# A change to a kernel

A Trainium2 kernel in Tile. Each change is traced through the code before it is run; then its result is given, and at the end why.

## The inputs

From the reference program:

~~~python
kernel_name = 'mk_adj_resnorm_d2_adj_256_572df4'
def setup_inputs(seed: int = 0):
    np.random.seed(seed)
    _w = jnp.asarray
    def _rec_inputs():
        import jax
        import jax.numpy as jnp
        _gk = jax.random.key(seed)
        x = -0.0002928 + 1 * jax.random.normal(jax.random.fold_in(_gk, 1), (16, 1024, 256), jnp.float32)
        _a = jax.random.bernoulli(jax.random.fold_in(_gk, 2), 0.015625, (1024, 1024))
        _a = jnp.logical_or(_a, jnp.swapaxes(_a, -1, -2))
        _a = jnp.logical_or(_a, jnp.eye(1024, dtype=bool))
        _af = _a.astype(jnp.float32)
        _af = _af * jax.random.uniform(jax.random.fold_in(_gk, 3), (1024, 1024), jnp.float32, 0.05, 5.06092)
        adj = _af
        return x, adj
    x, adj = _rec_inputs()
    def _L0_gnn_setup():
        import jax, jax.numpy as jnp
        import numpy as np
        HEADS = 4
        key = jax.random.key(seed)
        k1, k2, k3 = jax.random.split(key, 3)
        B, N, C = (16, 1024, 256)
        x = jax.random.normal(k1, (B, N, C), dtype=jnp.float32)
        para = jnp.ones((1, C, 32, 32), dtype=jnp.float32)
        adj = jax.random.normal(k2, (N, N), dtype=jnp.float32)
        kv_w = jax.random.normal(k3, (C, 2 * C), dtype=jnp.float32) * 0.02
        return {'x': x, 'para': para, 'adj': adj, 'kv_w': kv_w}
    _L0_gnn_all = _L0_gnn_setup()
    _L0_gnn_in = {k: v for k, v in _L0_gnn_all.items() if k in ('para', 'kv_w', )}
    del _L0_gnn_all
    def _L1_gnn_setup():
        import jax, jax.numpy as jnp
        import numpy as np
        N = 6890
        B = 32
        IN_DIM = 256
        HID_DIM = 128
        def _make_adj(key):
            a = jax.random.uniform(key, (N, N), dtype=jnp.float32)
            a = (a < 0.001).astype(jnp.float32)
            a = jnp.maximum(a, a.T)
            deg = jnp.sum(a, axis=1, keepdims=True)
            return a / jnp.maximum(deg, 1.0)
        def _graph_conv(x, adj, w_loop, w_neigh, b):
            loop = jnp.einsum('bnd,dh->bnh', x, w_loop)
            neigh = jnp.einsum('nm,bmh->bnh', adj, jnp.einsum('bnd,dh->bnh', x, w_neigh))
            return loop + neigh + b
        key = jax.random.key(seed)
        k = jax.random.split(key, 8)
        s1 = 1.0 / np.sqrt(IN_DIM)
        s2 = 1.0 / np.sqrt(HID_DIM)
        return {'x': jax.random.normal(k[0], (B, N, IN_DIM), dtype=jnp.float32), 'adj': _make_adj(k[1]), 'w1_loop': jax.random.normal(k[2], (IN_DIM, HID_DIM), dtype=jnp.float32) * s1, 'w1_neigh': jax.random.normal(k[3], (IN_DIM, HID_DIM), dtype=jnp.float32) * s1, 'b1': jnp.zeros((HID_DIM,), dtype=jnp.float32), 'w2_loop': jax.random.normal(k[4], (HID_DIM, IN_DIM), dtype=jnp.float32) * s2, 'w2_neigh': jax.random.normal(k[5], (HID_DIM, IN_DIM), dtype=jnp.float32) * s2, 'b2': jnp.zeros((IN_DIM,), dtype=jnp.float32)}
    _L1_gnn_all = _L1_gnn_setup()
    _L1_gnn_in = {k: v for k, v in _L1_gnn_all.items() if k in ('w1_loop', 'w1_neigh', 'b1', 'w2_loop', 'w2_neigh', 'b2', )}
    del _L1_gnn_all
    return {
        "x": x,
        "adj": adj,
        "L0_gnn_para": _L0_gnn_in["para"],
        "L0_gnn_kv_w": _L0_gnn_in["kv_w"],
        "L1_gnn_w1_loop": _L1_gnn_in["w1_loop"],
        "L1_gnn_w1_neigh": _L1_gnn_in["w1_neigh"],
        "L1_gnn_b1": _L1_gnn_in["b1"],
        "L1_gnn_w2_loop": _L1_gnn_in["w2_loop"],
        "L1_gnn_w2_neigh": _L1_gnn_in["w2_neigh"],
        "L1_gnn_b2": _L1_gnn_in["b2"],
    }
~~~

## The kernel

This version passes the check below. Parts that the changes do not touch are left out, as marked.

~~~python
import math
from contextlib import ExitStack
import concourse.bass as bass
import concourse.tile as tile
from concourse import mybir
from concourse.bass import ts
from concourse.masks import make_identity
from concourse._compat import with_exitstack
F32 = mybir.dt.float32
I32 = mybir.dt.int32
AF = mybir.ActivationFunctionType
ALU = mybir.AluOpType
# ... lines 13 to 28 left out
):
    nc = tc.nc
    B, N, C = x.shape
    P = 128
    NT = N // P
    NC = C // P
    HEADS = 4
    HD = C // HEADS
    HID = w1_loop.shape[1]
    FB = 512
    NJ = N // FB
# ... lines 40 to 45 left out
    ROWS = 31
    S = 32
    NB = N // S
    LIFT = 32.0
    UNITS = [(pair, j) for pair in range(NC) for j in range(NJ)]
    Q = P // S
    const = ctx.enter_context(tc.tile_pool(name="const", bufs=1))
    xpool = ctx.enter_context(tc.tile_pool(name="xpool", bufs=3))
    work = ctx.enter_context(tc.tile_pool(name="work", bufs=1))
    small = ctx.enter_context(tc.tile_pool(name="small", bufs=4))
    psum = ctx.enter_context(tc.tile_pool(name="psum", bufs=2, space=bass.MemoryType.PSUM))
    dram = ctx.enter_context(tc.tile_pool(name="dram", bufs=2, space=bass.MemoryType.DRAM))
    def big_psum(name):
        return psum.tile([P, N], F32, tag="big", name=name, bufs=3)
    def half_psum(name):
        return big_psum(name)[:, 0:FB]
    def bank_psum(name):
        return psum.tile([P, FB], F32, tag="bank", name=name, bufs=2)
    def load_x(b, name):
        xb = xpool.tile([P, NT, C], F32, tag="x", name=f"x_{name}")
        nc.sync.dma_start(out=xb, in_=x[b].rearrange("(t p) c -> p t c", p=P))
        return xb
    def row_tile(name):
        return work.tile([P, N], F32, tag="row", name=name, bufs=ROWS)
    def load_blocked(b, name):
        tiles = []
        for cc in range(NC):
            t = row_tile(f"xB_{name}_{cc}")
            for a in range(Q):
                c0 = cc * P + a * S
                nc.sync.dma_start(
                    out=t[a * S:(a + 1) * S, :].rearrange("k (bn r) -> k bn r", r=S),
                    in_=x[b, :, c0:c0 + S].rearrange("(bn k) r -> k bn r", k=S))
            tiles.append(t)
        return tiles
    x_first = xpool.tile([P, NT, C], F32, tag="x", name="x_0")
    kvw_sb = const.tile([P, NC, 2 * C], F32, name="kvw_sb")
# ... lines 83 to 85 left out
    for eng, cols in (nc.scalar, slice(0, C)), (nc.sync, slice(C, 2 * C)):
        eng.dma_start(out=kvw_sb[:, :, cols], in_=kv_w[:, cols].rearrange("(cc p) f -> p cc f", p=P))
    w1l_sb = const.tile([P, NC, HID], F32, name="w1l_sb")
    w1n_sb = const.tile([P, NC, HID], F32, name="w1n_sb")
    w2l_sb = const.tile([HID, C], F32, name="w2l_sb")
    w2n_sb = const.tile([HID, C], F32, name="w2n_sb")
    b1_sb = const.tile([HID, 1], F32, name="b1_sb")
    b2_sb = const.tile([P, C], F32, name="b2_sb")
    kv_sums = dram.tile([P, N], F32, tag="kv_sums", name="kv_sums", bufs=1)
    def sum_kv_weights():
        t = row_tile("kv_sums")
# ... lines 97 to 104 left out
    def load_weights():
# ... lines 106 to 110 left out
        nc.sync.dma_start(out=b2_sb, in_=b2.rearrange("(o f) -> o f", o=1).to_broadcast([P, C]))
# ... lines 112 to 115 left out
    ident = const.tile([P, P], F32, name="ident")
    make_identity(nc, ident)
    neg_half = const.tile([P, NB], F32, name="neg_half")
    nc.gpsimd.memset(neg_half, -0.5)
    ones_sb = const.tile([P, 1], F32, name="ones_sb")
    nc.gpsimd.memset(ones_sb, 1.0)
    fold = const.tile([P, Q, S], F32, name="fold")
# ... lines 123 to 128 stand in the diff
    far_adj = {n: dram.tile([2, P, N], F32, tag=f"adj_{n}", name=f"adjT_{n}", bufs=1)
               for n in (*QUARTERS.values(), 1, 2, 3, 4)}
    def fetch(n, name):
        rows = []
        for h in range(2):
            rows.append(row_tile(f"adj_{n}_{name}_{h}"))
            nc.sync.dma_start(out=rows[h], in_=far_adj[n][h])
        return rows
# ... lines 137 to 141 left out
    def fetch_quarters(name, ready=None):
        return {ij: (ready or {}).get(n) or fetch(n, name) for ij, n in QUARTERS.items()}
    def adj_block(i, j, k, quarters):
        return of_rows(quarters[i, j], k)
    def adj_sums(quarters, k):
        w11, w12, w21, w22 = (of_rows(quarters[ij], k) for ij in QUARTERS)
        t13, t24 = (row_tile(f"adjT_{n}_{k}") for n in (13, 24))
        t = {1: t13[:, 0:FB], 3: t13[:, FB:N], 2: t24[:, 0:FB], 4: t24[:, FB:N]}
# ... lines 150 to 155 left out
    def adj_blocked(mt):
        t = row_tile(f"adjB_{mt}")
        for a in range(Q):
            nc.sync.dma_start(
                out=t[a * S:(a + 1) * S, :].rearrange("k (bn r) -> k bn r", r=S),
                in_=adj[:, mt * P + a * S:mt * P + (a + 1) * S].rearrange("(bn k) r -> k bn r", k=S))
        return t
    def channel_major(blocked, name):
        dst = work.tile([P, NC, N], F32, tag="xT", name=name, bufs=2)
        for cc in range(NC):
            nc.vector.transpose(dst[:, cc, :], blocked[cc])
# ... lines 167 to 173 stand in the diff
                for cc in range(NC):
                    nc.tensor.transpose(pts[j][cc][:, ts(t - j * TJ, P)], xb[:, t, ts(cc, P)], ident)
            for cc in range(NC):
                (nc.vector.tensor_copy if cc else nc.scalar.copy)(xT[:, cc, ts(j, FB)], pts[j][cc])
# ... lines 178 to 184 stand in the diff
        for t in range(NT):
            nc.tensor.transpose(pc[:, ts(t, P)], c_col[:, t:t + 1].to_broadcast([P, P]), ident)
        c_row = work.tile([P, N], F32, tag="c_row", name="c_row_0")
        nc.scalar.copy(c_row, pc)
        return c_row
    def fold_sums(part, name, psum_tile=bank_psum):
        pm = psum_tile(f"{name}_ps")
        nc.tensor.matmul(pm[:, 0:NB], fold.rearrange("p a k -> p (a k)"), part[:, 0, :], start=True, stop=True)
# ... lines 193 to 210 stand in the diff
            nc.vector.bn_stats(st, xb[:, t, :])
            nc.vector.bn_aggr(mv[:, t, :], st)
    def reciprocal_deviation(mv, name, eps, count=NT):
        rstd = small.tile([P, NT], F32, tag="rstd", name=f"rstd_{name}", bufs=2)[:, 0:count]
        nc.vector.tensor_scalar_add(rstd, mv[:, :, 1], eps)
        nc.gpsimd.tensor_tensor(rstd, rstd, neg_half[:, 0:count], ALU.pow)
        return rstd
    def normalize(mv, rstd, xb, count=NT):
        for t in range(count):
            nc.vector.tensor_scalar(xb[:, t, :], xb[:, t, :], mv[:, t, 0:1], rstd[:, t:t + 1],
                                    op0=ALU.subtract, op1=ALU.mult)
    def layernorm(xb, name):
        mv = small.tile([P, NT, 2], F32, tag="mv", name=f"mv_{name}", bufs=2)
        statistics(mv, xb, range(NT), name)
        normalize(mv, reciprocal_deviation(mv, name, EPS), xb)
    def by_node(t):
        return t.rearrange("p (bn r) -> p bn r", r=S)
    class BlockedNorm:
        def __init__(self, xB, sums, name):
            self.xB, self.sums, self.name = xB, sums, name
        def mean(self):
            mean = small.tile([P, NB], F32, tag="mean", name=f"mean1_{self.name}", bufs=2)
            nc.vector.tensor_scalar_mul(mean, fold_sums(self.sums, f"sum1_{self.name}"), 1.0 / C)
            for cc in range(NC):
                x_cc = by_node(self.xB[cc])
                nc.vector.tensor_sub(x_cc, x_cc, mean.unsqueeze(2).to_broadcast([P, NB, S]))
        def squares(self):
            self.sq = [row_tile(f"sq_{self.name}_{cc}") for cc in range(NC)]
            for cc in range(NC):
                nc.scalar.activation(self.sq[cc], self.xB[cc], AF.Square)
        def sum_squares(self):
            self.part = small.tile([P, NC, NB], F32, tag="part", name=f"sq_part_{self.name}", bufs=2)
            for cc in range(NC):
                nc.vector.tensor_reduce(self.part[:, cc, :], by_node(self.sq[cc]), AX.X, ALU.add)
            join(self.part)
        def variance(self):
            self.rstd = small.tile([P, NB], F32, tag="rstd1", name=f"rstd1_{self.name}", bufs=2)
            nc.vector.tensor_scalar(self.rstd, fold_sums(self.part, f"sum2_{self.name}", half_psum), 1.0 / C, EPS,
                                    op0=ALU.mult, op1=ALU.add)
            nc.gpsimd.tensor_tensor(self.rstd, self.rstd, neg_half, ALU.pow)
        def scale(self):
            for cc in range(NC):
                x_cc = by_node(self.xB[cc])
                nc.vector.tensor_mul(x_cc, x_cc, self.rstd.unsqueeze(2).to_broadcast([P, NB, S]))
        def spread(self):
            self.x1T = channel_major(self.xB, f"x1T_{self.name}")
            self.nodes = nodes = dram.tile([N, C], F32, tag="x1d", name=f"x1d_{self.name}", bufs=3)
            for cc in range(NC):
                for a in range(Q):
                    c0 = cc * P + a * S
                    nc.sync.dma_start(out=nodes[:, c0:c0 + S].rearrange("(bn k) r -> k bn r", k=S),
                                      in_=by_node(self.xB[cc][a * S:(a + 1) * S, :]))
    def keys(b, xT, between=lambda: None):
        kT = work.tile([P, NC, N], F32, tag="kT", name=f"kT_{b}")
        for kb in range(NC):
            pk = big_psum(f"k_ps_{b}_{kb}")
            for j in range(NJ):
# ... lines 268 to 274 left out
    def value_group(b, v, xT, g, copy):
        per = FB // C
        pv = bank_psum(f"v_ps_{b}_{g}")
        for i in range(per):
            for cc in range(NC):
                nc.tensor.matmul(pv[:, ts(i, C)], xT[:, cc, ts(g * per + i, P)], kvw_sb[:, cc, C:2 * C],
                                 start=(cc == 0), stop=(cc == NC - 1))
        copy(v[:, g * per:(g + 1) * per, :], pv.rearrange("p (i c) -> p i c", c=C))
    def values(b, xT, copy=nc.scalar.copy, groups=NT * C // FB):
        v = work.tile([P, NT, C], F32, tag="v", name=f"v_{b}")
# ... lines 285 to 287 left out
    class KeysValues:
        def __init__(self, b, xT):
            self.b, self.xT = b, xT
        def sums(self):
            w11, w12, w21, w22 = (self.xT[:, cc, ts(j, FB)] for cc in range(NC) for j in range(NJ))
            t13, t24 = (row_tile(f"K_{self.b}_{k}") for k in range(2))
            t1, t3, t2, t4 = t13[:, 0:FB], t13[:, FB:N], t24[:, 0:FB], t24[:, FB:N]
# ... lines 295 to 299 left out
        def load(self):
            t = row_tile(f"kv_sums_{self.b}")
            nc.sync.dma_start(out=t, in_=kv_sums)
            self.a = []
            for k in range(2):
                a11, a21, a12, a22 = (kvw_sb[:, cc, ts(2 * k + kb, P)] for cc in range(NC) for kb in range(NC))
                s1, s2, s3, s4 = (t[:, ts(4 * k + n, P)] for n in range(4))
                self.a.append({1: a11, 2: a12, 3: s4, 4: a22, 5: s1, 6: s2, 7: s3})
        def key(self, n, dst, again=False):
            nc.tensor.matmul(dst, self.a[0][n], self.w[n], start=not again, stop=True, skip_group_check=again)
        def value(self, n, dst, again=False):
            for t in range(TJ):
                nc.tensor.matmul(dst[:, ts(t, P)], self.w[n][:, ts(t, P)], self.a[1][n],
                                 start=not again and t == 0, stop=True, skip_group_check=again or t > 0)
        def run(self, between=lambda: None, later=lambda: None):
            b = self.b
            kT = work.tile([P, NC, N], F32, tag="kT", name=f"kT_{b}")
            v = work.tile([P, NT, C], F32, tag="v", name=f"v_{b}")
            def copies(name):
                s12, s34 = (row_tile(f"{name}snap_{b}_{k}") for k in range(2))
                return s12[:, 0:FB], s12[:, FB:N], s34[:, 0:FB], s34[:, FB:N]
# ... lines 321 to 326 left out
            copy, add = nc.scalar.copy, nc.vector.tensor_add
# ... lines 328 to 334 left out
            add(kT[:, 0, 0:FB], p1, k_next)
            self.value(2, v_next)
            add(block(0, 0), tiles(y1), tiles(v_next))
# ... lines 338 to 352 left out
            add(kT[:, 1, FB:N], u3, p7)
            add(block(1, 1), tiles(z3), tiles(y7))
            self.key(3, k_first, again=True)
            copy(kT[:, 0, FB:N], k_first)
# ... lines 357 to 359 left out
            add(kT[:, 1, 0:FB], u1, k_next)
            self.value(4, v_next, again=True)
            add(block(1, 0), tiles(z1), tiles(v_next))
            return kT, v
    class Queries:
        def __init__(self, b, xb):
            self.b, self.xb = b, xb
            self.wg, self.adj = {}, {}
            self.pg = None
        def load(self, t):
            self.adj[t] = row_tile(f"adj_{self.b}_{t}")
            nc.sync.dma_start(out=self.adj[t], in_=adj[t * P:(t + 1) * P, :])
        def load_para(self):
            self.para = []
            for cb in range(NC):
                self.para.append(row_tile(f"para_{self.b}_{cb}"))
                nc.sync.dma_start(out=self.para[cb],
                                  in_=para[:, cb * P:(cb + 1) * P].rearrange("o p a b -> (o p) (a b)"))
        def weigh(self, t):
            self.likeness(t)
            self.times_adj(t)
# ... lines 381 to 387 stand in the diff
            nc.vector.scalar_tensor_tensor(wg, wg, 1.0, self.adj.pop(t), op0=ALU.add, op1=ALU.mult)
        def step(self, t):
            if t == 0:
                self.pg = [big_psum(f"g_ps_{self.b}_{cb}") for cb in range(NC)]
            wg = self.wg.pop(t)
            for cb in range(NC):
                for j in range(NJ):
                    nc.tensor.matmul(self.pg[cb][:, ts(j, FB)], self.xb[:, t, ts(cb, P)], wg[:, ts(j, FB)],
                                     start=(t == 0), stop=(t == NT - 1))
        def end(self):
            qT = work.tile([P, NC, N], F32, tag="qT", name=f"qT_{self.b}")
            for cb in range(NC):
                nc.vector.tensor_mul(qT[:, cb, :], self.pg[cb], self.para[cb])
                nc.scalar.activation(qT[:, cb, :], qT[:, cb, :], AF.Relu, scale=QSCALE)
            return qT
    class FastQueries(Queries):
        def __init__(self, b, xb):
            super().__init__(b, xb)
            self.T = {}
        def block(self, i, j):
            return self.xb[:, j * TJ:(j + 1) * TJ, ts(i, P)]
        def left(self, eng):
            s12, s34 = (row_tile(f"S_{self.b}_{k}").rearrange("p (s t c) -> p s t c", s=2, c=P) for k in range(2))
# ... lines 411 to 414 left out
            self.S = [s12[:, 0], s12[:, 1], s34[:, 0], s34[:, 1]]
        def right(self, k):
            lo, hi = self.wg[k], self.wg[TJ + k]
            h0, h1 = ts(0, FB), ts(1, FB)
            t12 = row_tile(f"T_{self.b}_{k}")
            if k % 2 == 0:
                self.t4 = row_tile(f"T4_{self.b}_{k}")
# ... lines 422 to 427 left out
        def pair(self, k):
# ... lines 429 to 431 left out
        def step(self, k, halfway=None, at=7):
# ... lines 433 to 437 left out
            lo, hi = self.wg.pop(k), self.wg.pop(TJ + k)
            t12, t4 = self.T.pop(k)
            h0, h1 = ts(0, FB), ts(1, FB)
            terms = {1: (self.block(0, 0), lo[:, h0]), 2: (self.block(0, 1), hi[:, h0]), 3: (self.S[3], hi[:, h1]),
                     4: (self.block(1, 1), t4), 5: (self.S[0], t12[:, h0]), 6: (self.S[1], t12[:, h1]),
                     7: (self.S[2], lo[:, h1])}
# ... lines 444 to 448 left out
        def end(self, between, aside):
            qT = work.tile([P, NC, N], F32, tag="qT", name=f"qT_{self.b}")
            u = row_tile(f"U_{self.b}")
            h0, h1 = ts(0, FB), ts(1, FB)
            p = self.p
            add = nc.vector.tensor_add
            p1 = row_tile(f"P1_{self.b}")[:, h0]
            nc.scalar.copy(p1, p[1])
            aside()
            add(u[:, h0], p1, p[6])
            add(qT[:, 0, h0], p1, p[2])
            add(u[:, h1], u[:, h0], p[7])
            add(qT[:, 1, h0], u[:, h1], p[4])
            between()
            add(qT[:, 1, h1], u[:, h1], p[5])
            add(u[:, h0], u[:, h0], p[5])
            add(qT[:, 0, h1], u[:, h0], p[3])
            self.qT = qT
            return qT
        def scale(self):
            for cb in range(NC):
                nc.vector.tensor_mul(self.qT[:, cb, :], self.qT[:, cb, :], self.para[cb])
                nc.scalar.activation(self.qT[:, cb, :], self.qT[:, cb, :], AF.Relu, scale=QSCALE)
    class Attention:
        def __init__(self, b, xB, qT, kT, v):
            self.b, self.xB, self.qT, self.kT, self.v = b, xB, qT, kT, v
# ... lines 475 to 481 stand in the diff
                name = f"s_{b}_{u}_{mt}"
                split = first is not None and (first + mt) % 4 == 2
                if split:
                    halves = [bank_psum(f"{name}_{s}") for s in range(2)]
                else:
                    ps = big_psum(name)
                    halves = [ps[:, ts(s, FB)] for s in range(2)]
                for s in range(2):
                    rows = slice(s * HD, (s + 1) * HD)
                    nc.tensor.matmul(halves[s], self.kT[rows, pair, ts(mt, P)], self.qT[rows, pair, ts(j, FB)],
                                     start=True, stop=True)
                pr = row_tile(f"pr_{b}_{u}_{mt}")
                if split:
                    for s in range(2):
                        nc.scalar.activation(pr[:, ts(s, FB)], halves[s], AF.Exp)
# ... lines 497 to 516 stand in the diff
            prs = self.pr.pop(u)
            for mt in range(NT):
                for s in range(2):
                    nc.tensor.matmul(pav[s * HD:(s + 1) * HD, :],
                                     self.v[:, mt, pair * P + s * HD:pair * P + (s + 1) * HD],
                                     prs[mt][:, ts(s, FB)], start=(mt == 0), stop=(mt == NT - 1))
            self.o[u] = pav
            if turned:
                self.turn(u)
        def turn(self, u):
            name, pav = f"o_{self.b}_{u}", self.o[u]
            self.o[u] = work.tile([P, FB], F32, tag="o", name=name) if u % 2 else row_tile(name)[:, 0:FB]
            nc.vector.transpose(self.o[u], pav)
        def add(self, *units):
            b, half = self.b, FB // S
            u0, n = units[0], len(units)
            pd = bank_psum(f"den_ps_{b}_{u0}")
            den = pd[:, 0:2 * half * n]
            part = [self.parts.pop(u) for u in units][0]
            nc.tensor.matmul(den, fold.rearrange("p a k -> p (a k)"),
                             part[:, u0 % 2:u0 % 2 + n, :].rearrange("p u k -> p (u k)"), start=True, stop=True)
            den = den.rearrange("p (u s h) -> p u s h", u=n, s=2)
            rden = self.rden[:, u0 * half:(u0 + n) * half].rearrange("p (u h) -> p u h", u=n)
            for s in range(2):
                rows = slice(s * HD, (s + 1) * HD)
                nc.vector.reciprocal(rden[rows], den[rows, :, s, :])
            for k, u in enumerate(units):
                pair, j = UNITS[u]
                o = by_node(self.o.pop(u))
                nc.vector.tensor_mul(o, o, rden[:, k, :].unsqueeze(2).to_broadcast([P, half, S]))
                dst = by_node(self.xB[pair][:, ts(j, FB)])
                nc.vector.tensor_add(dst, dst, o)
                nc.vector.tensor_reduce(self.sums[:, pair, ts(j, half)], dst, AX.X, ALU.add)
            if u == len(UNITS) - 1:
                join(self.sums)
        def watch(self):
# ... lines 553 to 555 left out
    def safe_attention(b, xb, qT, kT, v):
        for pair in range(NC):
            for j in range(NJ):
                pav = bank_psum(f"zav_{b}_{pair}_{j}")
                den = small.tile([P, TJ, 2], F32, tag="den", name=f"zden_{b}_{pair}_{j}", bufs=2)
                for s in range(2):
                    rows = slice(s * HD, (s + 1) * HD)
                    probs = []
                    for i in range(TJ):
                        t = j * TJ + i
                        ps = big_psum(f"zs_{b}_{pair}_{t}_{s}")
                        for mj in range(NJ):
                            nc.tensor.matmul(ps[:, ts(mj, FB)], qT[rows, pair, ts(t, P)],
                                             kT[rows, pair, ts(mj, FB)], start=True, stop=True)
                        nmax = small.tile([P, 1], F32, tag="nmax", name=f"znmax_{b}_{pair}_{t}_{s}")
                        nc.vector.tensor_reduce(nmax, ps, AX.X, ALU.max, negate=True)
                        pr = row_tile(f"zpr_{b}_{pair}_{t}_{s}")
                        nc.scalar.activation(pr, ps, AF.Exp, bias=nmax, accum_out=den[:, i, s:s + 1])
                        probs.append(pr)
                    for mt in range(NT):
                        pt = big_psum(f"zpT_ps_{b}_{pair}_{j}_{s}_{mt}")
                        for i in range(TJ):
                            nc.tensor.transpose(pt[:, ts(i, P)], probs[i][:, ts(mt, P)], ident)
                        pT = work.tile([P, FB], F32, tag="row", name=f"zpT_{b}_{pair}_{j}_{s}_{mt}", bufs=ROWS)
                        nc.vector.tensor_copy(pT, pt[:, 0:FB])
                        nc.tensor.matmul(pav[rows, :], v[:, mt, pair * P + s * HD:pair * P + (s + 1) * HD], pT,
                                         start=(mt == 0), stop=(mt == NT - 1))
                oT = row_tile(f"zoT_{b}_{pair}_{j}")[:, 0:FB]
                nc.scalar.copy(oT, pav)
                rden = small.tile([P, TJ, 2], F32, tag="zrden", name=f"zrden_{b}_{pair}_{j}", bufs=2)
                nc.vector.reciprocal(rden, den)
                po = bank_psum(f"zo_ps_{b}_{pair}_{j}")
                for i in range(TJ):
                    nc.tensor.transpose(po[:, ts(i, P)], oT[:, ts(i, P)], ident)
                for i in range(TJ):
                    t = j * TJ + i
                    for s in range(2):
                        cols = slice(pair * P + s * HD, pair * P + (s + 1) * HD)
                        nc.vector.scalar_tensor_tensor(
                            xb[:, t, cols], po[:, i * P + s * HD:i * P + (s + 1) * HD], rden[:, i, s:s + 1],
                            xb[:, t, cols], op0=ALU.mult, op1=ALU.add)
    def blocked_of(xb, name):
        tiles = []
        for cc in range(NC):
            t = row_tile(f"x1B_{name}_{cc}")
            dst = t.rearrange("p (t i r) -> p t i r", i=Q, r=S)
            for i in range(Q):
                for a in range(Q):
                    c0 = cc * P + a * S
                    nc.sync.dma_start(out=dst[a * S:(a + 1) * S, :, i, :], in_=xb[i * S:(i + 1) * S, :, c0:c0 + S])
            tiles.append(t)
        return tiles
    class GraphConv:
        def __init__(self, b, xT, nodes=None, x=None):
            self.b, self.xT, self.nodes, self.x = b, xT, nodes, x
        def load_x(self):
            self.x = xpool.tile([P, NT, C], F32, tag="x", name=f"x1_{self.b}")
            nc.sync.dma_start(out=self.x, in_=self.nodes.rearrange("(t p) c -> p t c", p=P))
        def inner(self):
# ... lines 615 to 620 left out
            self.t1 = row_tile(f"t1_{b}").rearrange("p (t f) -> p t f", f=HID)
# ... lines 622 to 626 left out
        def relu(self, j, src):
            if j == 0:
                self.h1T = row_tile(f"h1T_{self.b}")
            nc.scalar.activation(self.h1T[:, ts(j, FB)], src, AF.Relu, bias=b1_sb, scale=1.0 / LIFT)
        def first(self, quarters, between=None):
            for j in range(NJ):
                ph = half_psum(f"h1_ps_{self.b}_{j}")
                self.loop(ph, j, start=True)
                for mt in range(NT):
                    if (j, mt) == (0, TJ) and between:
                        between()
                    nc.tensor.matmul(ph, self.t1[:, mt, :], adj_block(mt // TJ, j, mt % TJ, quarters),
                                     start=False, stop=(mt == NT - 1))
                self.relu(j, ph)
        def turn_blocks(self):
            h1B = row_tile(f"h1B_{self.b}")
            nc.vector.transpose(h1B, self.h1T)
            self.h1d = dram.tile([N, HID], F32, tag="h1d", name=f"h1d_{self.b}", bufs=2)
# ... lines 645 to 651 left out
        def turn(self, j):
            if j == 0:
                self.h1 = row_tile(f"h1_{self.b}")
            pt = half_psum(f"h1n_ps_{self.b}_{j}")
            for i in range(TJ):
                nc.tensor.transpose(pt[:, ts(i, P)], self.h1T[:, ts(j * TJ + i, P)], ident)
            nc.scalar.copy(self.h1[:, ts(j, FB)], pt)
# ... lines 659 to 697 left out
        def finish_aside(self, dst):
            shift = small.tile([P, NT], F32, tag="shift", name=f"shift_{self.b}", bufs=1)
            nc.vector.scalar_tensor_tensor(shift, self.mv[:, :, 0], -1.0, self.rstd, op0=ALU.mult, op1=ALU.mult)
            for t in range(NT):
                nc.scalar.activation(self.x[:, t, :], self.x[:, t, :], AF.Identity, bias=shift[:, t:t + 1],
                                     scale=self.rstd[:, t:t + 1])
            nc.sync.dma_start(out=dst.rearrange("(t p) c -> p t c", p=P), in_=self.x)
        def ending(self, dst, quarters, aside):
            per = FB // C
            parts, banks = [], {}
            def leave(g, mv, rstd, aside=True):
                rows = self.x[:, g * per:(g + 1) * per, :]
                if aside:
# ... lines 711 to 713 left out
                    for i in range(per):
                        nc.scalar.activation(rows[:, i, :], rows[:, i, :], AF.Identity, bias=shift[:, i:i + 1],
                                             scale=rstd[:, i:i + 1])
# ... lines 717 to 742 left out
    class Joined:
        def __init__(self, c1, c2):
            self.c1, self.c2, self.b = c1, c2, c1.b
            self.far = {}
        def fetch(self, *names):
            for n in names:
                self.far[n] = fetch(n, self.b)
        def left(self, eng):
            t1 = [self.c1.t1[:, j * TJ:(j + 1) * TJ, :] for j in range(2)]
            h1 = [self.c2.h1[:, ts(j, FB)].rearrange("p (t f) -> p t f", f=HID) for j in range(2)]
            s12, s34 = (row_tile(f"R_{self.b}_{k}").rearrange("p (s t f) -> p s t f", s=2, f=HID) for k in range(2))
# ... lines 754 to 758 left out
        def product(self, n, dst, start=False, again=False):
            rows = self.far[{1: "00", 2: "10", 3: "11", 4: 4, 5: 1, 6: 2, 7: 3}[n]]
            for k in range(TJ):
                nc.tensor.matmul(dst, self.x[n][:, k, :], of_rows(rows, k),
                                 start=(start and k == 0), stop=(k == TJ - 1), skip_group_check=again)
        def run(self, between=None):
            c1, c2, b = self.c1, self.c2, self.b
            between = between or {}
            def turn_to(n):
                for f in between.get(n, ()):
                    f()
            first, third, second = (half_psum(f"hu_ps_{b}_{i}") for i in range(3))
            s12, s34 = (row_tile(f"snap_{b}_{k}") for k in range(2))
            p1, u1, u3, p7 = s12[:, 0:FB], s12[:, FB:N], s34[:, 0:FB], s34[:, FB:N]
            c1.loop(third, 0, start=True)
            self.product(1, first, start=True)
            nc.scalar.copy(p1, first)
            turn_to(1)
            self.product(2, third)
            nc.vector.tensor_add(p1, p1, third)
            turn_to(2)
            self.product(6, first, again=True)
            nc.scalar.copy(u1, first)
            c1.relu(0, p1)
            turn_to(6)
            self.product(7, second, start=True)
            nc.scalar.copy(p7, second)
            turn_to(7)
            self.product(5, first, again=True)
            nc.scalar.copy(u3, first)
            turn_to(5)
            self.product(4, second, again=True)
            c2.uT = row_tile(f"uT_{c2.b}")
            nc.vector.tensor_add(c2.uT[:, 0:FB], u1, second)
            nc.gpsimd.tensor_add(c2.uT[:, FB:N], u3, p7)
            turn_to(4)
            c1.loop(first, 1, again=True)
            self.product(3, first, again=True)
            c1.relu(1, first)
            turn_to(3)
    def run():
        idle = bank_psum("idle")
        for _ in range(16):
            nc.tensor.transpose(idle[:, 0:P], ident, ident)
        xT, c_col = prepare_first(x_first)
# ... lines 804 to 809 left out
        tiles = {mt: adj_blocked(mt) for mt in (0, TJ, 1)}
        load_weights()
        def first_weights():
            q.c_row, q.c_col = first_row(c_col), c_col
# ... lines 814 to 820 left out
        xb = load_x(1, "1")
        quarters = {ij: [] for ij in QUARTERS}
        def turn_adj(mts):
            for mt in mts:
                i, k = mt // TJ, mt % TJ
                src = tiles.pop(mt)
                for j in range(NJ):
                    if k % 2 == 0:
                        quarters[i, j].append(row_tile(f"adjT_{i}{j}_{k // 2}"))
# ... lines 830 to 844 left out
        for b in range(B):
            more = b + 1 < B
            att = Attention(b, xB, qT, kT, v)
            c1, c2, c3 = (convs.get(b - k) for k in (1, 2, 3))
            both = Joined(c1, c2) if c2 else None
            if c1 and more:
                xb, blocked = coming
            if c2:
                c2.load_h1()
            if more:
                q = (FastQueries if c1 else Queries)(b + 1, xb)
            def load_next():
                nonlocal coming
                if b + 2 < B:
                    coming = load_x(b + 2, str(b + 2)), load_blocked(b + 2, str(b + 2))
# ... lines 860 to 863 left out
            def two_units(pair, before_first=lambda: None, before_second=lambda: None):
                u = NJ * pair
                att.outputs(u, half_psum, turned=False)
                before_first()
                att.turn(u)
                att.outputs(u + 1, turned=False)
                before_second()
                att.turn(u + 1)
            if more and not c1:
                for u in range(len(UNITS)):
                    att.scores(u)
                    if u:
                        att.add(u - 1)
                    att.outputs(u)
                    if u == 2:
                        for t in range(3):
# ... lines 880 to 891 stand in the diff
                att.add(0)
                att.outputs(1)
                for t in (0, TJ):
                    q.load(t)
                c1.inner()
                q.left(nc.gpsimd)
# ... lines 898 to 901 left out
                c1.first(quarters, lambda: (att.add(1), adj_sums(quarters, 1), adj_sums(quarters, 2), weigh_first()))
                c1.turn_blocks()
                att.scores(2)
                att.outputs(2)
# ... lines 906 to 909 left out
                att.scores(3)
                for t in (2, TJ + 2, 3, TJ + 3):
                    q.load(t)
                for t in (2, TJ + 2, 3, TJ + 3):
                    q.likeness(t)
                q.right(1)
# ... lines 916 to 934 stand in the diff
                          2: (lambda: att.add(0, 1),),
                          6: (lambda: q.likeness(0), lambda: c3 and c3.moments()),
                          7: (lambda: q.likeness(TJ),),
                          5: (weigh_first,),
                          4: (lambda: c3 and c3.finish(out[b - 3]),)})
                c2.last()
                c1.turn_blocks()
                att.both_scores(1)
# ... lines 943 to 946 left out
                    q.likeness(t)
                def weigh_second():
                    q.times_adj(1)
                    q.times_adj(TJ + 1)
                    q.right(1)
                two_units(1, before_second=weigh_second)
# ... lines 953 to 961 stand in the diff
                for t in range(3, NT):
                    q.load(t)
                for t in range(3, NT):
                    q.likeness(t)
                tiles[2] = adj_blocked(2)
                q.times_adj(3)
# ... lines 968 to 970 left out
                att.add(3)
                att.watch()
                for mt in (3, 5, 6, 7):
                    tiles[mt] = adj_blocked(mt)
# ... lines 975 to 978 left out
                norm.mean()
# ... lines 980 to 982 left out
                norm.squares()
                norm.sum_squares()
# ... lines 985 to 988 left out
                norm.variance()
# ... lines 990 to 993 left out
                kT, v = kv.run(later=lambda: (norm.scale(), norm.spread(), turn_adj((2, 3))))
                turn_adj((5, 6, 7))
            elif more:
                q.pair(2)
                q.step(0)
                q.step(1, lambda: att.add(*((2, 3) if both else (3,))), 5)
                q.pair(3)
                q.step(2, norm.mean)
# ... lines 1002 to 1004 left out
                qT = q.end(norm.sum_squares, norm.squares)
                xB = load_blocked(b + 1, f"a{b + 1}")
                load_next()
                kT, v = kv.run(norm.variance, q.scale)
                att.watch()
                if not c2:
                    adj_sums(quarters, 3)
                norm.scale()
                norm.spread()
            else:
                c2.load_x()
                both.fetch("00", "10", 2, 3)
# ... lines 1017 to 1024 stand in the diff
            convs[b] = GraphConv(b, norm.x1T, norm.nodes)
        c1, c2, c3, c4 = (convs[B - k] for k in (1, 2, 3, 4))
        both = Joined(c1, c2)
        both.fetch("00", "10", 2, 3, 1, 4, "11")
        quarters = fetch_quarters("e", both.far)
        c2.load_x()
        c1.inner()
        both.left(nc.vector)
# ... lines 1033 to 1035 left out
        both.run({2: (c3.moments,), 7: (lambda: c3.finish(out[B - 3]),), 4: (lambda: c1.turn(0),)})
        c2.last()
        c1.turn(1)
        c2.moments()
        c1.ending(out[B - 1], quarters, lambda: c2.finish_aside(out[B - 2]))
    with tc.manual_schedule():
        run()
    good = small.tile([P, 2], F32, tag="good", name="good", bufs=1)
    ext = small.tile([P, 2], F32, tag="ext", name="ext", bufs=1)
# ... lines 1045 to 1049 left out
    pn = bank_psum("good_ps")
    nc.tensor.matmul(pn[0:1, 0:1], good[:, 0:1], ones_sb, start=True, stop=True)
    n_good = small.tile([1, 1], I32, tag="n_good", name="n_good", bufs=1)
    nc.vector.tensor_copy(n_good, pn[0:1, 0:1])
    count = nc.values_load(n_good[0:1, 0:1])
    with tc.If(count < P):
        with tc.For_i(0, B, 1) as b:
# ... lines 1057 to 1063 stand in the diff
                q.weigh(t)
                q.step(t)
            q.load_para()
            safe_attention("z", xb, q.end(), kT, v)
            layernorm(xb, "za")
            conv = GraphConv("z", channel_major(blocked_of(xb, "z"), "x1T_z"), x=xb)
            quarters = fetch_quarters("z")
            conv.inner()
            conv.first(quarters)
            for j in range(NJ):
                conv.turn(j)
# ... lines 1075 to 1081 left out
def kernel(**inputs):
# ... lines 1083 to 1089 left out
    for name in _INS:
        a = _np.ascontiguousarray(inputs[name])
        arrays[f"in_{name}_dram"] = a
        args.append(nc.dram_tensor(f"in_{name}_dram", a.shape, _mybir.dt.from_np(a.dtype), kind="ExternalInput").ap())
    for i, (shape, dtype) in enumerate(_OUTS):
        dt = _mybir.dt.from_np(_np.dtype(dtype))
        args.append(nc.dram_tensor(f"out_{i}_dram", shape, dt, kind="ExternalOutput").ap())
# ... lines 1097 to 1101 left out
~~~

## The check

Each version is built for the chip and then run in the instruction-level simulator with its race detector on. The run must end, and the outputs must be finite and agree with the reference within bounds. A version can fail by a data race, a semaphore race, a deadlock, NaN or inf, wrong values, a read of memory that it has not written, or a refusal by the build. The simulator fills memory that was never written with NaN and refuses most reads of bytes that still belong to an earlier tile. Tile gives a tile its slot at its first write; tiles of one tag take their slots in the order in which the code first writes them, while other ready work may be reordered; a deadlock over slots is found when the kernel is built.

## Change 1, to the kernel above

~~~diff
--- before.py
+++ after.py
@@ -123,6 +123,10 @@
     nc.vector.tensor_reduce(fold[:, 0, :], ident.rearrange("p (i k) -> p k i", k=S), AX.X, ALU.add)
     for a in range(1, Q):
         nc.vector.tensor_copy(fold[:, a, :], fold[:, 0, :])
+    c_sums = const.tile([P, S + NT], F32, name="c_sums")
+    nc.gpsimd.memset(c_sums, 0.0)
+    squares = [c_sums[:, 0:S], c_sums[:, NT:NT + S]]
+    taken = []
     rden_min = const.tile([P, B], F32, name="rden_min")
     rden_max = const.tile([P, B], F32, name="rden_max")
     QUARTERS = {(0, 0): "00", (0, 1): "01", (1, 0): "10", (1, 1): "11"}
@@ -167,7 +171,7 @@
         return dst
     def prepare_first(xb):
         xT = work.tile([P, NC, N], F32, tag="xT", name="xT_0", bufs=2)
-        c_col = small.tile([P, NT], F32, tag="c_col", name="c_col_0", bufs=2)
+        c_col = small.tile([P, NT], F32, tag="c_col", name="c_col_0", bufs=1)
         pts = [[half_psum(f"xT_ps_0_{cc}") for cc in range(NC)], [bank_psum(f"xT_ps_1_{cc}") for cc in range(NC)]]
         for j in range(NJ):
             for t in range(j * TJ, (j + 1) * TJ):
@@ -178,7 +182,6 @@
         for j in range(NJ):
             rows = slice(j * TJ, (j + 1) * TJ)
             nc.vector.tensor_reduce(c_col[:, rows], xb[:, rows, :], AX.X, ALU.add)
-        nc.vector.tensor_scalar_mul(c_col, c_col, 1.0 / C)
         return xT, c_col
     def first_row(c_col):
         pc = big_psum("mean_ps")
@@ -193,18 +196,29 @@
         return pm[:, 0:NB]
     def join(part):
         nc.vector.tensor_add(part[:, 0, :], part[:, 0, :], part[:, 1, :])
-    def means(q, xb, name):
-        c_col = small.tile([P, NT], F32, tag="c_col", name=f"c_col_{name}", bufs=2)
-        for t in range(NT):
-            nc.scalar.activation(xb[:, t, :], xb[:, t, :], AF.Identity, accum_out=c_col[:, t:t + 1])
-        nc.gpsimd.tensor_scalar_mul(c_col, c_col, 1.0 / C)
-        line = dram.tile([1, N], F32, tag="line", name=f"line_{name}")
-        nc.sync.dma_start(out=line.rearrange("o (t p) -> p (o t)", p=P), in_=c_col)
-        q.c_col = c_col
-        def row():
-            q.c_row = work.tile([P, N], F32, tag="c_row", name=f"c_row_{name}")
-            nc.sync.dma_start(out=q.c_row, in_=line.to_broadcast([P, N]))
-        return row
+    class NodeSums:
+        def __init__(self, q, xb, name):
+            self.q, self.name = q, name
+            self.square = squares[len(taken) % 2]
+            taken.append(name)
+            q.c_col = self.square[:, 0:NT]
+            for t in range(NT):
+                nc.scalar.activation(xb[:, t, :], xb[:, t, :], AF.Identity, accum_out=self.square[:, t:t + 1])
+        def turn(self):
+            self.turned = small.tile([P, S], F32, tag="mean", name=f"c_turned_{self.name}", bufs=2)
+            nc.vector.transpose(self.turned, self.square)
+        def line(self):
+            self.nodes = dram.tile([1, N], F32, tag="line", name=f"line_{self.name}")
+            dst = self.nodes.rearrange("o (t a r) -> a (o t) r", a=Q, r=S)
+            for a in range(Q):
+                nc.sync.dma_start(out=dst[a], in_=self.turned[a * S:a * S + NT, :])
+        def row(self):
+            self.q.c_row = work.tile([P, N], F32, tag="c_row", name=f"c_row_{self.name}")
+            nc.sync.dma_start(out=self.q.c_row, in_=self.nodes.to_broadcast([P, N]))
+        def all(self):
+            self.turn()
+            self.line()
+            self.row()
     def statistics(mv, xb, ts_, name):
         for t in ts_:
             st = small.tile([P, nc.vector.BN_STATS_DIM], F32, tag="st", name=f"st_{name}_{t}")
@@ -381,7 +395,7 @@
         def likeness(self, t):
             wg = row_tile(f"wg_{self.b}_{t}")
             nc.scalar.activation(wg, self.c_row, AF.Abs, bias=self.c_col[:, t:t + 1], scale=-1.0)
-            nc.scalar.activation(wg, wg, AF.Tanh, scale=-0.5)
+            nc.scalar.activation(wg, wg, AF.Tanh, scale=-0.5 / C)
             self.wg[t] = wg
         def times_adj(self, t):
             wg = self.wg[t]
@@ -475,7 +489,7 @@
             self.parts, self.o, self.pr = {}, {}, {}
             self.rden = small.tile([P, len(UNITS) * FB // S], F32, tag="rden", name=f"rden_{b}", bufs=2)
             self.sums = small.tile([P, NC, NB], F32, tag="sums", name=f"sums_{b}", bufs=2)
-        def scores(self, u, first=None):
+        def scores(self, u, first=None, summed=True):
             b, (pair, j) = self.b, UNITS[u]
             self.pr[u] = prs = []
             for mt in range(NT):
@@ -497,20 +511,29 @@
                 else:
                     nc.scalar.activation(pr, ps, AF.Exp)
                 prs.append(pr)
+                if summed:
+                    self.collect(u, mt)
+            if summed:
+                self.partial(u)
+        def collect(self, u, *mts):
+            prs = self.pr[u]
+            for mt in mts:
                 if mt == 1:
-                    acc = row_tile(f"acc_{b}_{u}")
-                    nc.vector.tensor_add(acc, prs[0], pr)
+                    self.acc = row_tile(f"acc_{self.b}_{u}")
+                    nc.vector.tensor_add(self.acc, prs[0], prs[1])
                 elif mt > 1:
-                    nc.vector.tensor_add(acc, acc, pr)
+                    nc.vector.tensor_add(self.acc, self.acc, prs[mt])
+        def partial(self, u):
+            b = self.b
             accB = row_tile(f"accB_{b}_{u}")
-            nc.vector.transpose(accB, acc)
+            nc.vector.transpose(accB, self.acc)
             if u % 2 == 0:
                 self.part = small.tile([P, 2, N // S], F32, tag="den_part", name=f"den_part_{b}_{u}", bufs=2)
             nc.vector.tensor_reduce(self.part[:, u % 2, :], by_node(accB), AX.X, ALU.add)
             self.parts[u] = self.part
-        def both_scores(self, pair):
+        def both_scores(self, pair, summed=True):
             for j in range(NJ):
-                self.scores(NJ * pair + j, j * NT)
+                self.scores(NJ * pair + j, j * NT, summed or j == 0)
         def outputs(self, u, psum_tile=bank_psum, turned=True):
             b, (pair, j) = self.b, UNITS[u]
             pav = psum_tile(f"av_{b}_{u}")
@@ -880,12 +903,11 @@
                             q.load(t)
                             q.weigh(t)
                     if u == 0:
-                        means(q, xb, str(b + 1))()
+                        NodeSums(q, xb, str(b + 1)).all()
             elif more and not both:
                 att.scores(0)
                 att.outputs(0)
-                row = means(q, xb, str(b + 1))
-                row()
+                NodeSums(q, xb, str(b + 1)).all()
                 kv = KeysValues(b + 1, channel_major(blocked, f"xT_{b + 1}"))
                 att.scores(1)
                 kv.sums()
@@ -916,19 +938,26 @@
                 att.add(2)
                 att.outputs(3)
             elif more:
-                att.both_scores(0)
-                row = means(q, xb, str(b + 1))
                 both.fetch("00", "10")
                 c2.load_x()
-                row()
+                att.both_scores(0, summed=False)
+                nodes = NodeSums(q, xb, str(b + 1))
+                att.collect(1, 1, 2, 3)
+                nodes.turn()
+                att.collect(1, *range(4, NT))
+                att.partial(1)
                 def next_xT():
                     ready["xT"] = channel_major(blocked, f"xT_{b + 1}")
                 two_units(0, before_second=next_xT)
                 kv = KeysValues(b + 1, ready["xT"])
                 kv.sums()
+                both.fetch(2, 3)
+                nodes.line()
+                both.fetch(1)
+                nodes.row()
                 for t in (0, TJ):
                     q.load(t)
-                both.fetch(2, 3, 1, 4, "11")
+                both.fetch(4, "11")
                 c1.inner()
                 both.left(nc.gpsimd)
                 both.run({1: (lambda: q.left(nc.gpsimd),),
@@ -953,9 +982,9 @@
             else:
                 att.both_scores(0)
                 two_units(0)
-                att.add(0, 1)
                 att.both_scores(1)
                 two_units(1)
+                att.add(0, 1)
             norm = BlockedNorm(xB, att.sums, str(b))
             if more and not c1:
                 kv = KeysValues(b + 1, ready["xT"])
@@ -1017,8 +1046,8 @@
                 c1.inner()
                 both.left(nc.gpsimd)
                 both.fetch(1, 4, "11")
-                both.run({1: (lambda: att.add(2, 3), att.watch), 2: (norm.mean, norm.squares, norm.sum_squares), 7: (norm.variance,),
-                          5: (norm.scale, norm.spread)})
+                both.run({1: (lambda: att.add(2, 3), att.watch), 6: (norm.mean, norm.squares, norm.sum_squares),
+                          5: (norm.variance,), 4: (norm.scale, norm.spread)})
                 c1.turn(0)
                 c2.last()
                 c1.turn(1)
@@ -1057,7 +1086,7 @@
             xb = load_x(b, "z")
             xT = channel_major(load_blocked(b, "z"), "xT_z")
             q = Queries("z", xb)
-            means(q, xb, "z")()
+            NodeSums(q, xb, "z").all()
             kT, v = keys("z", xT), values("z", xT)
             for t in range(NT):
                 q.load(t)
~~~

### Trace

1. The hunks in order.
 - Constants: new `c_sums` [128, 40], memset to 0. `squares` are columns 0:32 and 8:40, and `taken` counts uses.
 - `prepare_first`: `c_col` gets bufs=1 and loses its multiply by 1/C.
 - `means` becomes `NodeSums`: sums go into a square, then a vector transpose into tag "mean", four stores to the DRAM `line`, and a broadcast load of `c_row`.
 - `likeness`: the Tanh scale becomes `-0.5 / C`.
 - `scores` is split into `collect` and `partial`, with flag `summed`; `both_scores` passes it on.
 - The early branches call `NodeSums(...).all()`.
 - The `elif more` branch with `both`: fetches move ahead of the scores, unit 1's sums are deferred, and `line` and `row` come later.
 - The last batch: `att.add(0, 1)` moves behind `two_units(1)`, and the norm steps move to later keys of `both.run`.
 - The fallback uses `NodeSums("z")`.

2. Does the transpose read unwritten bytes? S=32 and NT=8, so the squares cover columns 0:32 and 8:40 of 40. `nc.gpsimd.memset(c_sums, 0.0)` writes all 40. The sums lie in columns 0:8 or 8:16. Square 0 also sees the other square's sums in columns 8:16, but they land in rows 8..15 of each turned block, and only `self.turned[a * S:a * S + NT, :]` is stored. No unwritten byte is reached.

3. Is the node order right? The Trainium skill's VectorE page says the transpose works on 32×32 blocks. So turned[32a+t, r] = square[32a+r, t], the sum for node 128t+32a+r. The destination `"o (t a r) -> a (o t) r"` gives address 128t+32a+r: for a=0,t=0 it is 0..31, for a=2,t=3 it is 448..479, for a=3,t=7 it is 992..1023. All 1024 elements are written before `row` reads them.

4. Is the scale consistent? `c_row` and `c_col` are both sums now, for the first batch through `first_row(c_col)` too. |sum difference| × 0.5/C equals |mean difference| × 0.5. Values agree.

5. Can a square be overwritten while in use? Consecutive batches alternate squares, so b+1 uses one and b+2 the other. Reuse two batches later is a write after reads inside the one tile `c_sums`, whose overlaps Tile tracks. `accum_out` filled a never-written tile in the earlier code, so it does not depend on initial contents. Operands are SBUF only; none is in PSUM for the Pool memset.

6. Tag "mean" has 2 slots. Turned and mean tiles are both [128, 32]. The order runs turned(b+1), mean(b), turned(b+2), and the stores of `line` come before `norm.mean` in that branch. No tile's reader stands behind a later claim of its slot.

7. Does deferring unit 1's sums lose one? `both_scores(0, summed=False)` gives `summed` True for j=0 and False for j=1. Then `collect(1, 1, 2, 3)` makes acc = pr0+pr1, adds 2 and 3, and `range(4, NT)` adds 4..7. `partial(1)` writes column 1 of the part made by unit 0. Unit 0 replaced `self.acc` only before its own transpose, so the sums are complete.

8. Row slots, 31: do the earlier fetches overflow? Printed live tiles around `partial(1)`: xB 2, blocked 2, h1 1 (its line is left out), c2's `h1T` 1, four fetched, 16 `pr`, acc and accB, about 28. Later the fetch total is unchanged, 6 + 2 loads + 4 against 2 loads + 10. The printed lines show no overflow. `row` precedes the first `q.likeness(0)` at key 6, so `c_row` exists by then. xpool has 3 slots for xb, c3.x and c2.x, the same set as before.

9. Last batch, the move of `att.add(0, 1)`. What does it keep alive? Parts: `den_part` has bufs=2, and units 0-1 and 2-3 take one each, so this fits. The outputs: `turn` does
`self.o[u] = work.tile([P, FB], F32, tag="o", name=name) if u % 2 else row_tile(name)[:, 0:FB]`.
Odd units take tag "o" with no `bufs`, and the pool is `tc.tile_pool(name="work", bufs=1)`. There is one slot.

10. By hand through the new order, which is `both_scores(0)`, `two_units(0)`, `both_scores(1)`, `two_units(1)`, `att.add(0, 1)`:
 - `two_units(0)`: turn(0) writes a row tile; turn(1) writes o_1 into the only "o" slot.
 - `two_units(1)`: turn(2) writes a row tile; turn(3) must first write o_3, again tag "o".
 - The last readers of o_1 are in `add(0, 1)`: `o = by_node(self.o.pop(u))`, `tensor_mul(o, o, ...)`, `tensor_add(dst, dst, o)`. They now stand after turn(3).
 So `nc.vector.transpose(self.o[3], pav)` waits for a release that later Vector instructions must give. In the written order they cannot pass the waiting transpose.

11. Could scheduling put `add(0, 1)` in front? It has no data dependence on turn(3), so reordering of ready work would open the cycle. But `run()` is under `with tc.manual_schedule():`, whose name and the hand-interleaved calls indicate issue in the written order. In the removed arrangement `att.add(0, 1)` stood between the two `two_units`, so o_1 was finished before o_3. The middle batches still have that: `2: (lambda: att.add(0, 1),)` in `both.run` precedes `two_units(1, ...)`. The `more and not both` branch calls `att.add(1)` before `att.outputs(3)`. Only the last batch breaks it.

12. Remaining places. The norm in the last batch follows `att.add(2, 3)` at key 1, with keys running 1, 2, 6, 7, 5, 4, 3, so 6, 5, 4 keep mean, variance, scale in order. For `mean` the sums of all four units exist by key 1. In the fallback `NodeSums("z")` takes square 15 % 2 = 1 after 15 earlier uses, which is written by the memset and refilled each trip.

13. Weighing: data layout, scales and square reuse close. The single "o" slot, asked for by turn(3) while o_1 awaits a later `add`, is met on every written-order schedule and is found while building. The only doubt is whether the builder may hoist the add. The forecast is a deadlock over slots.

Verdict before the run: it deadlocks (chance of passing: 10 in 100).

### Result

The version deadlocked.

~~~text
DeadlockException: Deadlock detected!
Tile o_15_3_11894 (needed by I-11895, InstStreamTranspose from kernel.py::552) is waiting for a slot of tag 'o' of pool 'work' (bufs=1); all of that tag's slots are held by o_15_1_11745.
Tile den_ps_15_2_11973 (needed by I-11974, InstMatmult from kernel.py::559) is waiting for a slot of tag 'bank' of pool 'psum' (bufs=2); all of that tag's slots are held by av_15_3_11877, den_ps_15_0_11896.
If the tiles on a line above must be live at the same time, raise bufs= for their tag or give some of them another tag.
  line 1126, in kernel: with _tile.TileContext(nc) as tc:
~~~

## Trying a fix

Steps 9 and 10 found it: o_15_3, written by the transpose I-11895, waits for tag 'o' (bufs=1), held by o_15_1 until `att.add(0, 1)`. The 'bank' line follows: av_15_3 awaits that transpose. The add must precede `turn(3)`; `before_second` keeps it behind both output products.

~~~diff
--- before.py
+++ after.py
@@ -984,6 +984,5 @@
                 two_units(0)
                 att.both_scores(1)
-                two_units(1)
-                att.add(0, 1)
+                two_units(1, before_second=lambda: att.add(0, 1))
             norm = BlockedNorm(xB, att.sums, str(b))
             if more and not c1:
~~~

The add's last reads of o_15_1 now stand before `att.turn(u + 1)`, so the one 'o' slot comes free. New overlap: av_15_3 and den_ps_15_0 share 'bank', filling its 2 slots, which the message shows they both obtained; both are freed before den_ps_15_2. The remaining risk is a fault hidden behind this one, in the moved norm steps or the fallback; printed 'big' and row counts there appear to fit. Chance of passing: 86 in 100.

The patched version passed the check.

The pass confirms that the single "o" slot was the fault and that no second one lay behind it for the check; the patched version was not run on a chip. The patch cures the fault for the check. It gives up only the placing of `add(0, 1)` behind `turn(3)`; the norm steps stay moved. The slot `before_first`, or a line in front of `two_units(1)`, would also precede `turn(3)`, but neither was run.

## Why change 1 failed

The deciding rule is one live tile per slot: when all of its tag's slots are held, a tile's first write waits until the last use of a slot's earlier tile is done. It comes from the message, which shows the wait, and from the pool's `bufs=1`, which counts where the call of `turn` names none. Before the change, `att.add(0, 1)` between the two `two_units` calls read the odd unit's output out before the next odd `turn`.

On a chip. The build stops while the instructions are being ordered, so no program exists and nothing reaches a chip.

The trace in hindsight. Step 10 decided it. No step counted the two "bank" slots, but their line in the message is no second fault: `av_15_3` is read by the waiting transpose, and `den_ps_15_0` by the reciprocals behind it on VectorE. The result settles step 11's doubt: the add's Vector reads of `o_15_1` were not hoisted in front of the transpose, though its matmul on TensorE had already taken `den_ps_15_0`. Step 8's row count rested partly on left-out lines; the patched version, which builds and passes with the earlier fetches in place, bears out that the rows fit.

To carry over. When a consumer call is moved later past other calls that allocate the same tags, look up each tag's `bufs`, including the pool default where the tile call names none, and check that no reader of the old tile depends on the next first write or stands behind it in the same engine's order.
